# Finer interleaving of the layer-norm transposes, the value/router projection and the attention value products on the scalar and tensor engines

A Trainium2 kernel in raw Bass, reviewed for correctness before it was run.

## The reference

~~~python
import numpy as np
import jax
import jax.numpy as jnp
def _softmax(x, axis=-1):
    return jax.nn.softmax(x, axis=axis)
def _gelu(x):
    return jax.nn.gelu(x, approximate=True)
def _silu(x):
    return jax.nn.silu(x)
def _sigmoid(x):
    return jax.nn.sigmoid(x)
def _layernorm(x, axis=-1, eps=1e-05):
    m = jnp.mean(x, axis=axis, keepdims=True)
    v = jnp.var(x, axis=axis, keepdims=True)
    return (x - m) / jnp.sqrt(v + eps)
def _scatter_add(tgt, idx, src, axis=0):
    return tgt.at[idx].add(src)
def _segment_sum(src, seg, n):
    return jax.ops.segment_sum(src, seg, n)
kernel_name = 'mk_prb_d1_jaxref_r8_58ccf2'
def setup_inputs(seed: int=0):
    np.random.seed(seed)
    _w = jnp.asarray
    def _L0_attn_setup():
        import jax, jax.numpy as jnp
        import numpy as np
        B, S, D = (2, 256, 256)
        N_HEADS, N_KV_HEADS = (16, 4)
        HEAD_DIM = D // N_HEADS
        def _apply_rope(xh, positions):
            Dh = xh.shape[-1]
            half = Dh // 2
            freqs = 1.0 / 10000.0 ** (jnp.arange(half, dtype=jnp.float32) / half)
            angles = positions[:, None].astype(jnp.float32) * freqs[None, :]
            cos, sin = (jnp.cos(angles), jnp.sin(angles))
            xp = xh.reshape(*xh.shape[:-1], half, 2)
            x0, x1 = (xp[..., 0], xp[..., 1])
            r0 = x0 * cos - x1 * sin
            r1 = x0 * sin + x1 * cos
            return jnp.stack([r0, r1], axis=-1).reshape(xh.shape)
        key = jax.random.key(seed)
        ks = jax.random.split(key, 5)
        x = jax.random.normal(ks[0], (B, S, D), dtype=jnp.float32)
        W_q = jax.random.normal(ks[1], (D, D), dtype=jnp.float32) * 0.02
        W_k = jax.random.normal(ks[2], (D, N_KV_HEADS * HEAD_DIM), dtype=jnp.float32) * 0.02
        W_v = jax.random.normal(ks[3], (D, N_KV_HEADS * HEAD_DIM), dtype=jnp.float32) * 0.02
        W_o = jax.random.normal(ks[4], (D, D), dtype=jnp.float32) * 0.02
        return {'x': x, 'W_q': W_q, 'W_k': W_k, 'W_v': W_v, 'W_o': W_o}
    _L0_attn_in = _L0_attn_setup()
    def _L0_ffn_setup():
        import jax, jax.numpy as jnp
        import numpy as np
        NUM_EXPERTS = 8
        TOP_K = 2
        HIDDEN = 256
        INTER = 256
        SWIGLU_LIMIT = 7.0
        BATCH, SEQ = (4, 256)
        key = jax.random.key(seed)
        k0, k1, k2, k3, k4 = jax.random.split(key, 5)
        x = jax.random.normal(k0, (BATCH, SEQ, HIDDEN), jnp.float32)
        Wr = jax.random.normal(k1, (HIDDEN, NUM_EXPERTS), jnp.float32) * 0.02
        Wg = jax.random.normal(k2, (NUM_EXPERTS, HIDDEN, INTER), jnp.float32) * 0.02
        Wu = jax.random.normal(k3, (NUM_EXPERTS, HIDDEN, INTER), jnp.float32) * 0.02
        Wd = jax.random.normal(k4, (NUM_EXPERTS, INTER, HIDDEN), jnp.float32) * 0.02
        return {'hidden_states': x, 'Wr': Wr, 'Wg': Wg, 'Wu': Wu, 'Wd': Wd}
    _L0_ffn_in = _L0_ffn_setup()
    _d = {'L0_attn_x': _L0_attn_in['x'], 'L0_attn_W_q': _L0_attn_in['W_q'], 'L0_attn_W_k': _L0_attn_in['W_k'], 'L0_attn_W_v': _L0_attn_in['W_v'], 'L0_attn_W_o': _L0_attn_in['W_o'], 'L0_ffn_Wr': _L0_ffn_in['Wr'], 'L0_ffn_Wg': _L0_ffn_in['Wg'], 'L0_ffn_Wu': _L0_ffn_in['Wu'], 'L0_ffn_Wd': _L0_ffn_in['Wd']}
    _x0 = _d['L0_attn_x']
    _d['L0_attn_x'] = jax.random.normal(jax.random.fold_in(jax.random.key(seed), 1), (2, 1024, 256), dtype=_x0.dtype)
    del _x0
    return _d
def reference(L0_attn_x, L0_attn_W_q, L0_attn_W_k, L0_attn_W_v, L0_attn_W_o, L0_ffn_Wr, L0_ffn_Wg, L0_ffn_Wu, L0_ffn_Wd):
    def _L0_attn_ref(x, W_q, W_k, W_v, W_o):
        import jax, jax.numpy as jnp
        import numpy as np
        B, S, D = (2, 256, 256)
        N_HEADS, N_KV_HEADS = (16, 4)
        HEAD_DIM = D // N_HEADS
        def _apply_rope(xh, positions):
            Dh = xh.shape[-1]
            half = Dh // 2
            freqs = 1.0 / 10000.0 ** (jnp.arange(half, dtype=jnp.float32) / half)
            angles = positions[:, None].astype(jnp.float32) * freqs[None, :]
            cos, sin = (jnp.cos(angles), jnp.sin(angles))
            xp = xh.reshape(*xh.shape[:-1], half, 2)
            x0, x1 = (xp[..., 0], xp[..., 1])
            r0 = x0 * cos - x1 * sin
            r1 = x0 * sin + x1 * cos
            return jnp.stack([r0, r1], axis=-1).reshape(xh.shape)
        b, s, d = x.shape
        positions = jnp.arange(s)
        rep = N_HEADS // N_KV_HEADS
        Q = (x @ W_q).reshape(b, s, N_HEADS, HEAD_DIM).transpose(0, 2, 1, 3)
        K = (x @ W_k).reshape(b, s, N_KV_HEADS, HEAD_DIM).transpose(0, 2, 1, 3)
        V = (x @ W_v).reshape(b, s, N_KV_HEADS, HEAD_DIM).transpose(0, 2, 1, 3)
        Qr = _apply_rope(Q, positions)
        K_rep = jnp.tile(K, (1, rep, 1, 1))
        V_rep = jnp.tile(V, (1, rep, 1, 1))
        Kr = _apply_rope(K_rep, positions)
        scores = jnp.einsum('bhqd,bhkd->bhqk', Qr, Kr) / HEAD_DIM ** 0.5
        weights = jax.nn.softmax(scores, axis=-1)
        out = jnp.einsum('bhqk,bhkd->bhqd', weights, V_rep)
        out = out.transpose(0, 2, 1, 3).reshape(b, s, d)
        return out @ W_o
    def _L0_ffn_ref(hidden_states, Wr, Wg, Wu, Wd):
        import jax, jax.numpy as jnp
        import numpy as np
        NUM_EXPERTS = 8
        TOP_K = 2
        HIDDEN = 256
        INTER = 256
        SWIGLU_LIMIT = 7.0
        BATCH, SEQ = (4, 256)
        router_logits = jnp.einsum('bsh,he->bse', hidden_states, Wr)
        topk_logits, selected = jax.lax.top_k(router_logits, TOP_K)
        router_probs = jax.nn.softmax(topk_logits, axis=-1)
        out = jnp.zeros_like(hidden_states)
        for e in range(NUM_EXPERTS):
            w_e = jnp.where(selected == e, router_probs, 0.0).sum(axis=-1, keepdims=True)
            g = jnp.einsum('bsh,hi->bsi', hidden_states, Wg[e])
            g = jnp.clip(jax.nn.silu(g), -SWIGLU_LIMIT, SWIGLU_LIMIT)
            u = jnp.einsum('bsh,hi->bsi', hidden_states, Wu[e])
            h = jnp.einsum('bsi,ih->bsh', g * u, Wd[e])
            out = out + h * w_e
        return out
    x = L0_attn_x
    xn = _layernorm(x, axis=-1)
    x = x + _L0_attn_ref(xn, L0_attn_W_q, L0_attn_W_k, L0_attn_W_v, L0_attn_W_o) + _L0_ffn_ref(xn, L0_ffn_Wr, L0_ffn_Wg, L0_ffn_Wu, L0_ffn_Wd)
    return x
_drawn_inputs = setup_inputs
def setup_inputs(seed=0):
    import zlib
    import numpy as np
    out = dict(_drawn_inputs(seed))
    spreads = {}
    factors = {'L0_attn_W_q': 8.0,
     'L0_attn_W_k': 8.0,
     'L0_attn_W_v': 8.0,
     'L0_attn_W_o': 8.0,
     'L0_ffn_Wr': 5.458,
     'L0_ffn_Wg': 4.736,
     'L0_ffn_Wu': 4.683,
     'L0_ffn_Wd': 4.686}
    for name, (base, spread) in spreads.items():
        noise = np.random.default_rng([zlib.crc32(name.encode()), seed]).standard_normal(out[name].shape)
        drawn = base * np.exp(spread * noise) if base else spread * noise
        out[name] = jnp.asarray(drawn.astype(out[name].dtype))
    for name, factor in factors.items():
        out[name] = (out[name] * factor).astype(out[name].dtype)
    return out
~~~

## The kernel before

This version passed the check below.

Parts that the change does not touch are left out, as marked.

~~~python
import math
from contextlib import ExitStack
import numpy as np
import concourse.bass as bass
from concourse import mybir
F32 = mybir.dt.float32
F32R = mybir.dt.float32r
BF16 = mybir.dt.bfloat16
I32 = mybir.dt.int32
U32 = mybir.dt.uint32
ALU = mybir.AluOpType
ACT = mybir.ActivationFunctionType
X_AXIS = mybir.AxisListType.X
P = 128
HD = 16
LN_EPS = 1e-5
CLAMP = 7.0
FAR = 3.0e38
def build(nc, x, w_q, w_k, w_v, w_o, w_r, w_g, w_u, w_d, cos_t, sin_t, out):
    B, S, D = x.shape
    C = D // P
    NH = w_q.shape[1] // HD
    KV = w_k.shape[1] // HD
    R = NH // KV
    E, _, F = w_g.shape
    NT = B * S // P
    ST_T = S // P
    G = B * KV
    HALF = S // 2
    KT = S // P
    QT = HALF // P
    TB = 4
    STACK = 4 * HD
    QUART = HALF // 2
    NB = 4
    KCOLS = HALF + QUART
    SLOTS = 2 * NT + E - 1
    STEPS = R // 2 * QT
    NI = 4 * STEPS
    NTAKEN = 3 * STEPS
    NV = KV * HD + E
    SW = SLOTS + SLOTS % 2
# ... lines 43 to 46 left out
    q_hl = nc.dram_tensor("q_hl", [B, NH, 2 * HD, S], F32, kind="Internal").ap()
    k_hl = nc.dram_tensor("k_hl", [B, 2, 2, KV * HD, 2 * HALF], F32, kind="Internal").ap()
    xn_d = nc.dram_tensor("xn_d", [NT * P, D], F32, kind="Internal").ap()
    rows_out = nc.dram_tensor("rows_out", [SLOTS * P, D], F32, kind="Internal").ap()
    with ExitStack() as ctx:
        def sb(name, shape, dt=F32):
            return ctx.enter_context(nc.sbuf_tensor(name, shape, dt))
        def sem(name):
            return ctx.enter_context(nc.semaphore(name))
# ... lines 56 to 58 left out
        KC = KV // 2
# ... lines 60 to 65 left out
        wqk = sb("wqk", [P, C, (NH + KV) * HD])
        wvr = sb("wvr", [P, C, P])
        wo_s = sb("wo_s", [P, KV // 2, D])
        cos_s = sb("cos_s", [P, S])
# ... lines 70 to 75 left out
        raw_k = [sb(f"raw_k{m}", [KV * HD, HALF]) for m in range(2)]
        stats = [sb(f"stats{h}", [P, TB, 6]) for h in range(2)]
        mean_var = [sb(f"mean_var{h}", [P, TB, 2]) for h in range(2)]
        std = [sb(f"std{h}", [P, TB]) for h in range(2)]
        rstd = [sb(f"rstd{h}", [P, TB]) for h in range(2)]
        neg_shift = [sb(f"neg_shift{h}", [P, TB]) for h in range(2)]
        eps = sb("eps", [P, 1])
        v_all = sb("v_all", [P, NT, KV * HD])
# ... lines 84 to 147 left out
        rden = sb("rden", [P, HALF // 32])
        gain = [xn_t[0][:, i, :] for i in range(2)]
        larger = xn_t[1][:, 0, :]
        in_row = spare.bitcast(BF16)[:, 0:2 * NT * P].rearrange("p (n w) -> p n w", w=P)
        in_tile = rope_low[:, :, :].rearrange("p m q -> p (m q)").bitcast(BF16)[:, 0:2 * NT * 2 * SW].rearrange(
# ... lines 153 to 156 left out
        bank = [ctx.enter_context(nc.psum_tensor(f"bank{i}", [P, 1024], F32)) for i in range(4)]
        def half_bank(i):
            return bank[i // 2][:, 512 * (i % 2):512 * (i % 2) + 512]
        tr_ps = [half_bank(0), half_bank(1)]
        vr_ps = [half_bank(2 + k) for k in range(4)]
        pj_ps = {job: half_bank(i) for job, i in {(0, 0): 0, (0, 1): 1, (0, 2): 3, (2, 2): 6, (2, 0): 0, (2, 1): 1,
                                                  (1, 0): 4, (1, 1): 5, (3, 0): 6, (3, 1): 1}.items()}
# ... lines 164 to 189 left out
        xn_ready = sem("xn_ready")
        tr_ready = sem("tr_ready")
        xn_t_ready = sem("xn_t_ready")
        vr_ready = sem("vr_ready")
        vr_taken = sem("vr_taken")
        pj_ready = sem("pj_ready")
# ... lines 196 to 252 left out
        BLOCKS = 2 * B
        PARTS = [(k, m) for b in range(B) for k, m in ((2 * b, 2), (2 * b + 1, 2), (2 * b, 0), (2 * b, 1), (2 * b + 1, 0), (2 * b + 1, 1))]
        NP = len(PARTS)
        VECTOR_COS = (3, 5, 7, 9, 11)
        AHEAD = 2
        PART_SLOTS = (2, 4, 6, 8, 10, 12, 14, 16, 20, 24, 28, 32)
        KEYS_LOAD, FIRST_LOAD, SECOND_LOAD = 11, 12, 16
        LATE_LOADS = {22: (0,), 25: (1,), 28: (2, 3), 30: (4, 5)}
# ... lines 261 to 264 left out
        def projected(k, m):
            if m < 2:
                return xn_t[k][:, m, :]
            return rope_hi[k][:, :].bitcast(F32) if k < 2 else raw_k[k - 2]
        JOBS = [(0, 0), (0, 1), (0, 2), (2, 2), (2, 0), (2, 1), (1, 0), (1, 1), (3, 0), (3, 1)]
        COPIES = [(0, 0), (0, 1), (0, 2), (1, 2), (2, 0), (2, 1), (2, 2), (3, 2), (1, 0), (1, 1), (3, 0), (3, 1)]
# ... lines 271 to 278 left out
        FIRST_SHARED, SHARED = 16, 21
# ... lines 280 to 296 left out
        def _(sp):
            for k in range(2 * B):
                sp.dma_start(xs[:, k * TB:(k + 1) * TB, :], xt[:, k * TB:(k + 1) * TB, :]).then_inc(x_loaded[k], 16)
            wo_rows = w_o.rearrange("(r c s d) n -> r s d c n", r=R, s=2, d=HD)
            with sp.Fori(0, E) as e:
# ... lines 302 to 308 left out
            def store_part(q):
                k, m = PARTS[q]
                n, done = q % NB, qk_stored[q % NB]
                b, cols = k // 2, slice(k % 2 * HALF, (k % 2 + 1) * HALF)
                sp.wait_ge(lo_ready, q + 1)
                if m < 2:
# ... lines 315 to 317 left out
                else:
                    for u in range(2):
                        rows_u, cols_u = slice(KV * HD * u, KV * HD * (u + 1)), slice(HALF * u, HALF * (u + 1))
                        sp.dma_start(k_hl[b, k % 2, 0, :, cols_u], rope_hi[n][rows_u, :].bitcast(F32)).then_inc(done, 16)
                        sp.dma_start(k_hl[b, k % 2, 1, :, cols_u], rope_lo[n][rows_u, :].bitcast(F32)).then_inc(done, 16)
# ... lines 323 to 334 left out
            def load_ka(g, p):
                for half in range(2):
                    for j in range(2):
                        low, high = 2 * HD * j, STACK + 2 * HD * j
                        sp.dma_start(ka[p][low:low + 2 * HD, half, :].bitcast(F32),
                                     twice(g, j, half, slice(QUART, KCOLS))).then_inc(ka_loaded[p], 16)
                        sp.dma_start(ka[p][high:high + 2 * HD, half, :].bitcast(F32),
                                     twice(g, j, half, slice(0, HALF))).then_inc(ka_loaded[p], 16)
            def load_kb(g, p):
                for half in range(2):
                    for j in range(4):
                        sp.dma_start(kb[p][2 * HD * j:2 * HD * (j + 1), half, :].bitcast(F32),
                                     twice(g, j % 2, half, slice(HALF - P, 2 * HALF - P))).then_inc(kb_loaded[p], 16)
            def load_m(i):
                for n in range(4):
# ... lines 350 to 407 left out
        def _(pool):
# ... lines 409 to 417 left out
            pool.memset(eps[:, :], LN_EPS).then_inc(pool_made, 1)
            pool.memset(wvr[:, :, NV:], 0.0).then_inc(pool_made, 1)
            pool.iota(expert_no[:, :, :], pattern=[[0, 2 * NT], [1, E]], base=0, channel_multiplier=0,
                      allow_small_or_imprecise_dtypes=True).then_inc(pool_made, 1)
            pool.iota(limit[:, :, :], pattern=[[0, E], [P, NT]], base=0, channel_multiplier=0,
                      allow_small_or_imprecise_dtypes=True).then_inc(pool_made, 1)
            pool.iota(slot_no[:, :, :], pattern=[[1, SLOTS], [0, E]], base=0, channel_multiplier=0,
                      allow_small_or_imprecise_dtypes=True).then_inc(pool_made, 1)
            pool.iota(tile_first[:, :, :], pattern=[[0, 2], [P, NT], [0, 2]], base=0, channel_multiplier=0,
                      allow_small_or_imprecise_dtypes=True).then_inc(pool_made, 1)
            pool.iota(row_no[:, :], pattern=[[1, P]], base=0, channel_multiplier=0,
                      allow_small_or_imprecise_dtypes=True).then_inc(pool_made, 1)
            pool.iota(slot_row[:, :], pattern=[[1, SW]], base=0, channel_multiplier=0,
                      allow_small_or_imprecise_dtypes=True).then_inc(pool_made, 1)
            pool.memset(within[:, :, 1:], 1.0).then_inc(pool_made, 1)
            pool.memset(within[:, :, 0:1], 0.0).then_inc(pool_made, 1)
            pool.memset(starts[:, 0:1], 0.0).then_inc(pool_made, 1)
            pool.iota(partition_no[:, :], pattern=[[0, 1]], base=0, channel_multiplier=1,
                      allow_small_or_imprecise_dtypes=True).then_inc(pool_made, 1)
            for p in range(2):
                pool.memset(v_st[p][:, :, HD + 1:], 0.0).then_inc(pool_made, 1)
# ... lines 439 to 501 left out
                for k in range(2):
                    pool.tensor_scalar(y_got[k][:, :], y_got[k][:, :], gate[:, k, t:t + 1], None,
                                       ALU.mult).then_inc(mix, 1)
                pool.wait_ge(mix, 4 * t + 2)
                pool.tensor_tensor(y_got[0][:, :], y_got[0][:, :], y_got[1][:, :], ALU.add).then_inc(mix, 1)
                pool.wait_ge(mix, 4 * t + 3)
                pool.tensor_tensor(xs[:, t, :], xs[:, t, :], y_got[0][:, :], ALU.add).then_inc(mix, 1)
                pool.wait_ge(mix, 4 * t + 4)
            MIX_UNITS = 12
            for u in range(2 * G - 1):
                g, h = u // 2, u % 2
                pool.wait_ge(rden_ready, u + 1)
                if g % 2 == 0 and g:
                    pool.wait_ge(attn_ready, g - 1 + h)
                pool.tensor_tensor(side(o_n[h], g % 2), side(o_q, 0),
                                   rden[:, :].unsqueeze(2).to_broadcast([P, HALF // 32, HD]), ALU.mult).then_inc(divided, 1)
                if u < MIX_UNITS:
                    for t in range(u * NT // MIX_UNITS, (u + 1) * NT // MIX_UNITS):
                        mix_tile(t)
                if g % 2 and g < G - 1:
                    pool.wait_ge(attn_ready, g + h)
                    q0 = g // KV * S + h * HALF
                    pool.tensor_copy(attn_t[:, g % KV // 2, q0:q0 + HALF], o_t[h]).then_inc(o_t_free, 1)
                if h and g < G - 2:
                    pool.wait_ge(products_done, 2 * KT * (g + 1))
                    stage_v(g + 2, g % 2)
        @block.scalar
        def _(act):
            def by_chunk(w):
                return w.rearrange("(c p) n -> p c n", p=P)
            act.dma_start(wvr[:, :, 0:KV * HD], by_chunk(w_v)).then_inc(small_loaded, 16)
            act.dma_start(wvr[:, :, KV * HD:NV], by_chunk(w_r)).then_inc(small_loaded, 16)
            act.dma_start(wqk[:, :, 0:NH * HD], by_chunk(w_q)).then_inc(small_loaded, 16)
            act.dma_start(wqk[:, :, NH * HD:], by_chunk(w_k)).then_inc(small_loaded, 16)
            act.dma_start(cos_s[:, :], cos_t).then_inc(small_loaded, 16)
            act.dma_start(sin_s[:, :], sin_t).then_inc(small_loaded, 16)
            def copy_columns(k):
                for c in range(C):
                    act.wait_ge(tr_ready, C * k + c + 1)
                    act.activation(xn_t[k][:, c, :], tr_ps[c], ACT.Copy).then_inc(xn_t_ready, 1)
                act.wait_ge(xn_ready, 2 * (k + 1))
                act.dma_start(xn_d[k * TB * P:(k + 1) * TB * P, :].rearrange("(t p) d -> p t d", p=P),
                              xn[:, k * TB:(k + 1) * TB, :]).then_inc(xn_stored, 16)
            act.wait_ge(pool_made, 7)
            for k in range(2 * B):
                act.wait_ge(stats_ready, k + 1)
                act.activation(std[k % 2][:, :], mean_var[k % 2][:, :, 1], ACT.Sqrt, bias=eps[:, 0:1]).then_inc(std_ready, 1)
                act.wait_ge(shift_ready, k + 1)
                for j in range(TB // 2, TB):
                    last = act.activation(xn[:, k * TB + j, :], xs[:, k * TB + j, :], ACT.Identity,
                                          bias=neg_shift[k % 2][:, j:j + 1], scale=rstd[k % 2][:, j:j + 1])
                last.then_inc(xn_ready, 1)
                if k:
                    copy_columns(k - 1)
            copy_columns(2 * B - 1)
            act.wait_ge(diff_ready, 1)
            act.activation(gate_t[:, 1, :], gate_t[:, 0, :], ACT.Exp).then_inc(gate_exp, 1)
            def copy_projected(k, m):
                act.wait_ge(pj_ready, made(k, 2))
                if m < 2:
                    act.wait_ge(pj_ready, made(k, 1))
                    act.activation(projected(k, m), pj_ps[k, m], ACT.Copy).then_inc(pj_copied, 1)
                else:
                    rows_k = slice(KV * HD * (k % 2), KV * HD * (k % 2 + 1))
                    act.activation(projected(k, m)[0:KV * HD, :], pj_ps[k - k % 2, m][rows_k, :], ACT.Copy).then_inc(pj_copied, 1)
            expert_reg = act.alloc_register("act_expert")
            def take_weights(t):
                act.reg_load(expert_reg, slot_ei[0:1, bass.ds(t, 1)])
                e = act.snap(expert_reg, min_val=0, max_val=E - 1)
                act.activation(w_now[t % 2].rearrange("p c n -> p (c n)"),
                               wgu[:, e, :, :].rearrange("p c n -> p (c n)"), ACT.Copy).then_inc(weights_ready, 1)
            for k, m in COPIES[0:4]:
                copy_projected(k, m)
            act.wait_ge(hot_tile_ready, 1)
            act.activation(in_tile[:, :, 1, :], hot_tile, ACT.Copy, scale=partition_no[:, 0:1]).then_inc(in_tile_ready, 1)
            for k, m in COPIES[4:8]:
                copy_projected(k, m)
            act.wait_ge(experts_known, 1)
            act.wait_ge(experts_loaded, 16 * 3 * C * E)
            take_weights(0)
            def high_part(q):
                n = q % NB
                act.wait_ge(rope_done, q + 1)
                if q >= NB:
                    act.wait_ge(qk_stored[n], stored_before(q))
                act.activation(rope_hi[n][:, :], rope_a[n][:, :], ACT.Copy).then_inc(hi_ready, 1)
            def take_gain(v, k):
                act.wait_ge(mx_scored, scored(v, 4 * k))
                act.activation(gain[k % 2], max_bank(v, 4 * k), ACT.Relu).then_inc(gain_ready, 1)
            def first_gains(steps):
                for n in steps:
                    take_gain(n // STEPS, n % STEPS)
            def expert(t, i, last=False, beside=()):
                if not last:
                    act.wait_ge(xt_ready, t + 2)
                    act.activation(rows_t[1 - i].rearrange("p c n -> p (c n)"), xt_ps[1 - i],
                                   ACT.Copy).then_inc(rows_t_ready, 1)
                act.wait_ge(gu_ready, t + 1)
                act.activation(act_g[i], gu_ps[i][:, 0:F], ACT.Silu).then_inc(silu_ready, 1)
# ... lines 601 to 606 left out
            act.activation(rows_t[0].rearrange("p c n -> p (c n)"), xt_ps[0],
                           ACT.Copy).then_inc(rows_t_ready, 1)
            take_weights(1)
            def store_y(t, i):
# ... lines 611 to 623 left out
            store_y(SLOTS - 3, (SLOTS - 3) % 4)
            def exps(u, first=False, ahead=True):
                for kt in range(KT):
                    s = KT * u + kt
# ... lines 628 to 633 left out
                    if ahead:
                        take_gain(u + 2, kt)
            exps(0, True)
            for u in range(1, 2 * G):
                exps(u, ahead=u < 2 * G - 2)
        @block.vector
        def _(dve):
            dve.sem_inc(o_free, 1)
            for b in range(B):
                for h in range(2):
                    k = 2 * b + h
                    t0 = b * ST_T + h * TB
                    N_LN = 2
                    dve.wait_ge(x_loaded[k], 16)
                    if k >= 2:
                        dve.wait_ge(xn_ready, 2 * (k - 1))
                    for j in range(1 if k >= 2 else 0, TB):
                        last = nc.vector.bn_stats(stats[h][:, j, :], xs[:, t0 + j, :])
                    last.then_inc(dve_ln, 1)
                    dve.wait_ge(dve_ln, N_LN * k + 1)
                    for j in range(TB):
                        last = nc.vector.bn_aggr(mean_var[h][:, j, :], stats[h][:, j, :])
                    last.then_inc(stats_ready, 1)
                    if 1 <= k < 2 * B - 1:
                        dve.wait_ge(x_loaded[k + 1], 16)
                        if k >= 2:
                            dve.wait_ge(xn_ready, 2 * (k - 1))
                        nc.vector.bn_stats(stats[1 - h][:, 0, :], xs[:, t0 + TB, :])
                    dve.wait_ge(std_ready, k + 1)
                    nc.vector.reciprocal(rstd[h][:, :], std[h][:, :]).then_inc(dve_ln, 1)
                    dve.wait_ge(dve_ln, N_LN * k + 2)
                    dve.wait_ge(stats_ready, k + 1)
                    nc.vector.scalar_tensor_tensor(neg_shift[h][:, :], mean_var[h][:, :, 0], -1.0, rstd[h][:, :],
                                                   ALU.mult, ALU.mult).then_inc(shift_ready, 1)
                    for j in range(TB // 2):
                        last = nc.vector.tensor_scalar(xn[:, t0 + j, :], xs[:, t0 + j, :], mean_var[h][:, j, 0:1],
                                                       rstd[h][:, j:j + 1], ALU.subtract, ALU.mult)
                    last.then_inc(xn_ready, 1)
            for b in range(B):
                for h in range(2):
                    k = 2 * b + h
                    t0 = b * ST_T + h * TB
                    dve.wait_ge(vr_ready, k + 1)
                    vr = vr_ps[k].rearrange("p (t n) -> p t n", t=TB)
                    nc.vector.tensor_copy(logits[:, t0:t0 + TB, :], vr[:, :, KV * HD:NV]).then_inc(vr_taken, 1)
                    nc.vector.tensor_copy(v_all[:, t0:t0 + TB, :], vr[:, :, 0:KV * HD]).then_inc(vr_taken, 1)
            n_route = [0]
            def link(ins):
# ... lines 682 to 723 left out
            dve.wait_ge(xn_stored, 16 * 2 * B)
            dve.wait_ge(tr_ready, C * 2 * B)
            def in_pairs(a):
                return a.rearrange("p n (a b) -> p n a b", b=2)
# ... lines 728 to 736 left out
            for i in range(4):
                n = slice(8 * i, 8 * (i + 1))
                nc.vector.tensor_tensor(in_pairs(in_row[:, n, :]), of_number(place_row[:, n, :], P), of_column(row_no[:, :], 8),
                                        ALU.is_equal).then_inc(in_row_ready, 1)
# ... lines 741 to 810 left out
            def join_maxima(v, h):
                dve.wait_ge(mx_taken, taken(v + 1, 0))
                nc.vector.tensor_reduce(neg_mx[:, :], mx[h][:, :, :], X_AXIS, ALU.max, negate=True).then_inc(neg_mx_ready, 1)
            def split_maxima(v, h):
                neg = neg_mx[:, :].rearrange("p (s n) -> p s n", s=2)
# ... lines 816 to 907 left out
                    nc.vector.tensor_tensor(fin[t % 4], wo_ps[t % 3][:, 0:D], xs[:, t, :], ALU.add).then_inc(fin_ready, 1)
            dve.wait_ge(mix, 4 * NT)
            finish(0)
            turn_output(u)
            invert_sums(u)
            dve.wait_ge(divided, u + 1)
            nc.vector.transpose(attn_t[:, KC - 1, (B - 1) * S:(B - 1) * S + HALF], o_n[0]).then_inc(attn_ready, 1)
            finish(1)
            turn_output(u + 1)
            invert_sums(u + 1)
            dve.wait_ge(rden_ready, u + 2)
            nc.vector.tensor_tensor(side(o_n[1], 1), side(o_q, 0),
                                    rden[:, :].unsqueeze(2).to_broadcast([P, HALF // 32, HD]), ALU.mult).then_inc(divided, 1)
            dve.wait_ge(divided, u + 2)
            nc.vector.transpose(attn_t[:, KC - 1, (B - 1) * S + HALF:B * S], o_n[1]).then_inc(attn_ready, 1)
            finish(2)
        @block.tensor
        def _(pe):
            mm = nc.tensor.matmul
            pe.wait_ge(pool_made, 5)
            for _ in range(24):
                mm(idle_ps, ident[:, :], ident[:, :], start=True, stop=True)
            def columns(k):
                pe.wait_ge(xn_ready, 2 * (k + 1))
                for c in range(C):
                    if k:
                        pe.wait_ge(xn_t_ready, C * (k - 1) + c + 1)
                    for j in range(TB):
                        last = nc.tensor.transpose(tr_ps[c][:, j * P:(j + 1) * P],
                                                   xn[:, k * TB + j, c * P:(c + 1) * P], ident[:, :])
                    last.then_inc(tr_ready, 1)
            columns(0)
            for _ in range(10):
                mm(idle_ps, ident[:, :], ident[:, :], start=True, stop=True)
            pe.wait_ge(small_loaded, 16 * 6)
            pe.wait_ge(pool_made, 8)
            for k in range(2 * B):
                if k < 2 * B - 1:
                    columns(k + 1)
                pe.wait_ge(xn_t_ready, C * (k + 1))
                for j in range(TB):
                    for c in range(C):
                        last = mm(vr_ps[k][:, j * P:(j + 1) * P], xn_t[k][:, c, j * P:(j + 1) * P], wvr[:, c, :],
                                  start=(c == 0), stop=(c == C - 1))
                last.then_inc(vr_ready, 1)
            def project_block(k, m, chunks=range(C)):
                freed = {(2, 0): (0, 0), (2, 1): (0, 1), (3, 0): (3, 2), (3, 1): (2, 1)}.get((k, m))
                if freed is not None and chunks[0] == 0:
                    pe.wait_ge(pj_copied, copied(*freed))
                for c in chunks:
                    if m < 2:
                        last = mm(pj_ps[k, m], wqk[:, c, m * P:(m + 1) * P], xn_t[k][:, c, :],
                                  start=(c == 0), stop=(c == C - 1))
                    else:
                        for i in range(2):
                            last = mm(pj_ps[k, m][KV * HD * i:KV * HD * (i + 1), :], wqk[:, c, m * P:m * P + KV * HD],
                                      xn_t[k + i][:, c, :], start=(c == 0), stop=(c == C - 1), skip_group_check=True)
                if chunks[-1] == C - 1:
                    last.then_inc(pj_ready, 1)
            project_block(*JOBS[0])
            project_block(*JOBS[1])
            pe.wait_ge(vr_taken, 4 * B)
            project_block(*JOBS[2], [0])
            pe.wait_ge(choices_ready, 1)
            hot = onehot[:, :, :, :].rearrange("p k t e -> p e (k t)")
            mm(total_ps.rearrange("p (e n) -> p e n", e=E), ones_b[:, :], hot, start=True, stop=True).then_inc(counts_ready, 1)
            mm(rank_ps.rearrange("p (e n) -> p e n", e=E), earlier[:, :], hot, start=True, stop=True).then_inc(counts_ready, 1)
            project_block(*JOBS[2], [1])
            for k, m in JOBS[3:7]:
                project_block(k, m)
            pe.wait_ge(in_tile_ready, 2)
            for n in range(2 * NT):
                if n % 8 == 0:
                    pe.wait_ge(in_row_ready, n // 8 + 1)
                last = mm(inverse_ps, in_row[:, n, :], in_tile[:, n, :, :].rearrange("p s w -> p (s w)"),
                          start=(n == 0), stop=(n == 2 * NT - 1))
            last.then_inc(inverse_ready, 1)
            for k, m in JOBS[7:9]:
                project_block(k, m)
            project_block(*JOBS[9], [0])
            def score_first(v, q, p, k):
                i, j, rows = 4 * k, k // QT, slice(k % QT * P, (k % QT + 1) * P)
                if v or k:
                    pe.wait_ge(mx_taken, taken(v, 3 * k - 1))
                low, high = max_bank(v, i), max_bank(v, i + 1)
                mm(low.rearrange("p (c n) -> p c n", c=2), qs[q][0:STACK, j, rows], ka[p][0:STACK, :, QUART:HALF],
                   start=True, stop=True).then_inc(mx_scored, 1)
                mm(high.rearrange("p (c n) -> p c n", c=2), qs[q][STACK:P, j, rows], ka[p][STACK:P, :, 0:QUART],
                   start=True, stop=True).then_inc(mx_scored, 1)
            def score_high(v, q, p, k, waited=False):
                i, j, rows = 4 * k + 2, k // QT, slice(k % QT * P, (k % QT + 1) * P)
                if (v or k) and not waited:
                    pe.wait_ge(mx_taken, taken(v, 3 * k))
                mm(max_bank(v, i).rearrange("p (c n) -> p c n", c=2), qs[q][STACK:P, j, rows], ka[p][STACK:P, :, QUART:HALF],
                   start=True, stop=True).then_inc(mx_scored, 1)
            def score_low(v, q, p, k):
                i, j, rows = 4 * k + 3, k // QT, slice(k % QT * P, (k % QT + 1) * P)
                pe.wait_ge(gain_ready, STEPS * v + k + 1)
                mm(max_bank(v, i).rearrange("p (c n) -> p c n", c=2), qs[q][0:STACK, j, rows], ka[p][0:STACK, :, 0:QUART],
                   start=True, stop=True).then_inc(mx_scored, 1)
            def score_second(v, q, p, k, waited=False):
                if (v or k) and not waited:
                    pe.wait_ge(mx_taken, taken(v, 3 * k))
                pe.wait_ge(gain_ready, STEPS * v + k + 1)
                score_high(v, q, p, k, True)
                score_low(v, q, p, k)
            def first_step(n):
                v, k = n // STEPS, n % STEPS
                if k == 0:
                    pe.wait_ge(q_loaded[v], 64)
                i, j, rows = 4 * k, k // QT, slice(k % QT * P, (k % QT + 1) * P)
                for m, (half, keys) in enumerate(((slice(0, STACK), slice(QUART, HALF)), (slice(STACK, P), slice(0, QUART)),
                                                  (slice(STACK, P), slice(QUART, HALF)), (slice(0, STACK), slice(0, QUART)))):
                    if n and m == 0:
                        pe.wait_ge(gain_ready, n)
                    elif n:
                        pe.wait_ge(mx_taken, 3 * (n - 1) + m)
                    mm(max_bank(v, i + m).rearrange("p (c n) -> p c n", c=2), qs[v][half, j, rows], ka[0][half, :, keys],
                       start=True, stop=True).then_inc(mx_scored, 1)
            expert_reg = [pe.alloc_register(f"expert{i}") for i in range(4)]
            def load_expert(t, i):
# ... lines 1029 to 1035 left out
            def gate_up(t, i):
                pe.wait_ge(weights_ready, t + 1)
                pe.wait_ge(rows_t_ready, t + 1)
                for f in range(2 * F // P):
                    for c in range(C):
                        last = mm(gu_ps[i % 2][:, f * P:(f + 1) * P], w_now[i % 2][:, c, f * P:(f + 1) * P], rows_t[i % 2][:, c, :],
                                  start=(c == 0), stop=(c == C - 1))
                last.then_inc(gu_ready, 1)
            def down(t, i, y=None):
# ... lines 1045 to 1048 left out
                for c in range(C):
                    last = mm(y_ps[i % 2] if y is None else y, act_h[i % 2][:, c * P:(c + 1) * P], wdn[:, e, c, :],
                              start=(c == 0), stop=(c == C - 1))
                last.then_inc(y_ready, 1)
# ... lines 1053 to 1071 left out
            to_columns(0, 0)
            project_block(*JOBS[9], [1])
            for t in range(SLOTS):
                if t == FIRST_SHARED:
                    pe.wait_ge(stacks_padded, 5)
                    pe.wait_ge(pj_copied, len(COPIES))
                    pe.wait_ge(ka_loaded[0], 128)
                expert(t, t % 4, 16 * ((t + 1) // 4 + 1), beside=shared_with(t))
            down(SLOTS - 1, (SLOTS - 1) % 4, last_y_ps)
            def scores(q, v, p, kt, s, j, banks=None, parts=(0, 1)):
                if s is not None and parts[0] == 0:
                    pe.wait_ge(exp_done, 2 * (s - 1) + j + 1)
                out = [st_ps[j][:, i * HALF:(i + 1) * HALF] for i in range(2)]
                half = [slice(STACK * i, STACK * (i + 1)) for i in range(2)]
                first = (0, 2, 3, 1)[kt % QT]
                keys = slice(first * P, (first + 1) * P)
                if kt % QT == 0:
                    for i in parts:
                        mm(out[i], ones_r[half[i], :], ms[v][half[i], j, :], start=True, stop=False)
                for i in parts:
                    if i == 1 and banks is not None:
                        pe.wait_ge(mx_taken, banks)
                    last = mm(out[i], kb[p][half[i], kt // QT, keys], qs[q][half[i], j, :], start=False, stop=True, skip_group_check=kt % QT > 0)
                if parts[-1] == 1:
                    last.then_inc(st_ready, 1)
            def values(p, kt, s, u, columns=slice(0, HALF)):
                if columns.start == 0:
                    pe.wait_ge(exp_done, 2 * (s + 1))
                    if kt == 0:
                        pe.wait_ge(o_free, u + 1)
                for r in range(R):
                    last = mm(o_ps[32 * r:32 * (r + 1), columns], v_st[p][:, key_block(kt), :], probs[kt % 2][:, r, columns],
                              start=(kt == 0 and columns.start == 0), stop=(kt == KT - 1), skip_group_check=True)
                if columns.stop == HALF:
                    last.then_inc(products_done, 1)
            def values_between(q, kv, p, kt, s, u, score):
                values(p, kt, s, u, slice(0, P))
                scores(q, kv, p, kt + 1, s + 1, 1, None, (0,))
                score_high(*score)
                score_low(*score)
                scores(q, kv, p, kt + 1, s + 1, 1, None, (1,))
                values(p, kt, s, u, slice(P, HALF))
            def values_behind(q, kv, p, s, u, score):
                scores(q, kv, p, 1, s + 1, 1, None, (0,))
                score_high(*score)
                score_low(*score)
                scores(q, kv, p, 1, s + 1, 1, None, (1,))
                if u % 2 == 0:
                    pe.wait_ge(v_staged, u // 2 + 1)
                values(p, 0, s, u)
            pe.wait_ge(kb_loaded[0], 128)
            pe.wait_ge(m_loaded[0], 64)
            pe.wait_ge(mx_taken, taken(2, 0))
            scores(0, 0, 0, 0, None, 0)
            pe.wait_ge(y_copied, SLOTS)
            scores(0, 0, 0, 0, None, 1)
            def project_tile(t, chunks):
                for c in chunks:
                    if c == 0:
                        if t >= 3:
                            pe.wait_ge(fin_ready, t - 2)
                        if t == 0:
                            pe.wait_ge(wo_loaded, 16 * 2 * R)
                            pe.wait_ge(o_t_free, 2 + 2 * (G - 2) // 2)
                            pe.wait_ge(mx_taken, taken(2 * G, 0))
                    if c == KC - 1 and t == KT:
                        pe.wait_ge(attn_ready, G - 1)
                    if c == KC - 1 and t == KT + QT:
                        pe.wait_ge(attn_ready, G)
                    last = mm(wo_ps[t % 3][:, 0:D], attn_t[:, c, t * P:(t + 1) * P], wo_s[:, c, :],
                              start=(c == 0), stop=(c == KC - 1))
                if chunks[-1] == KC - 1:
                    last.then_inc(wo_ready, 1)
            def project(n, kt):
                jobs = [(t, c) for t in out_tiles(n) for c in range(KC)]
                for t, c in jobs[len(jobs) * kt // KT:len(jobs) * (kt + 1) // KT]:
                    project_tile(t, [c])
            def group(g, p, last):
                for h in range(2):
                    u = 2 * g + h
                    ahead = 2 * (1 - p) + h
                    for kt in range(KT):
# ... lines 1154 to 1180 left out
                        if not last:
                            score_second(u + 2, ahead, 1 - p, kt, True)
                        if last:
                            project(h, kt)
                        if h == 0 and kt == 0:
                            pe.wait_ge(v_staged, g + 1)
                        values(p, kt, s, u)
            for g in range(G):
                group(g, g % 2, g == G - 1)
# ... lines 1190 to 1203 left out
NAMES = ["L0_attn_x", "L0_attn_W_q", "L0_attn_W_k", "L0_attn_W_v", "L0_attn_W_o",
         "L0_ffn_Wr", "L0_ffn_Wg", "L0_ffn_Wu", "L0_ffn_Wd"]
def kernel(**inputs):
# ... lines 1207 to 1212 left out
    args = [nc.dram_tensor(n, a.shape, F32, kind="ExternalInput").ap() for n, a in arrays.items()]
    out = nc.dram_tensor("out", arrays["in_L0_attn_x"].shape, F32, kind="ExternalOutput").ap()
# ... lines 1215 to 1218 left out
~~~

## The change

The scalar engine now copies each block's two column chunks out of PSUM one at a time, the first of them while it would otherwise wait for the next block's shift. The tensor engine starts the value and router projection of a block as soon as chunk 0 has been copied, transposes the next block, then adds chunk 1. In the attention loop, the first slice of the value products moves behind the high score matmul, so that the scores are issued earlier.

~~~diff
--- before.py
+++ after.py
@@ -534,27 +534,32 @@
             act.dma_start(wqk[:, :, 0:NH * HD], by_chunk(w_q)).then_inc(small_loaded, 16)
             act.dma_start(wqk[:, :, NH * HD:], by_chunk(w_k)).then_inc(small_loaded, 16)
             act.dma_start(cos_s[:, :], cos_t).then_inc(small_loaded, 16)
             act.dma_start(sin_s[:, :], sin_t).then_inc(small_loaded, 16)
-            def copy_columns(k):
-                for c in range(C):
-                    act.wait_ge(tr_ready, C * k + c + 1)
-                    act.activation(xn_t[k][:, c, :], tr_ps[c], ACT.Copy).then_inc(xn_t_ready, 1)
+            def copy_columns(k, c):
+                act.wait_ge(tr_ready, C * k + c + 1)
+                act.activation(xn_t[k][:, c, :], tr_ps[c], ACT.Copy).then_inc(xn_t_ready, 1)
+            def store_normed(k):
                 act.wait_ge(xn_ready, 2 * (k + 1))
                 act.dma_start(xn_d[k * TB * P:(k + 1) * TB * P, :].rearrange("(t p) d -> p t d", p=P),
                               xn[:, k * TB:(k + 1) * TB, :]).then_inc(xn_stored, 16)
             act.wait_ge(pool_made, 7)
             for k in range(2 * B):
                 act.wait_ge(stats_ready, k + 1)
                 act.activation(std[k % 2][:, :], mean_var[k % 2][:, :, 1], ACT.Sqrt, bias=eps[:, 0:1]).then_inc(std_ready, 1)
+                if k:
+                    copy_columns(k - 1, 0)
                 act.wait_ge(shift_ready, k + 1)
                 for j in range(TB // 2, TB):
                     last = act.activation(xn[:, k * TB + j, :], xs[:, k * TB + j, :], ACT.Identity,
                                           bias=neg_shift[k % 2][:, j:j + 1], scale=rstd[k % 2][:, j:j + 1])
                 last.then_inc(xn_ready, 1)
                 if k:
-                    copy_columns(k - 1)
-            copy_columns(2 * B - 1)
+                    copy_columns(k - 1, 1)
+                    store_normed(k - 1)
+            for c in range(C):
+                copy_columns(2 * B - 1, c)
+            store_normed(2 * B - 1)
             act.wait_ge(diff_ready, 1)
             act.activation(gate_t[:, 1, :], gate_t[:, 0, :], ACT.Exp).then_inc(gate_exp, 1)
             def copy_projected(k, m):
                 act.wait_ge(pj_ready, made(k, 2))
@@ -940,17 +945,20 @@
             for _ in range(10):
                 mm(idle_ps, ident[:, :], ident[:, :], start=True, stop=True)
             pe.wait_ge(small_loaded, 16 * 6)
             pe.wait_ge(pool_made, 8)
+            def values_logits(k, c):
+                pe.wait_ge(xn_t_ready, C * k + c + 1)
+                for j in range(TB):
+                    last = mm(vr_ps[k][:, j * P:(j + 1) * P], xn_t[k][:, c, j * P:(j + 1) * P], wvr[:, c, :],
+                              start=(c == 0), stop=(c == C - 1), skip_group_check=True)
+                if c == C - 1:
+                    last.then_inc(vr_ready, 1)
             for k in range(2 * B):
+                values_logits(k, 0)
                 if k < 2 * B - 1:
                     columns(k + 1)
-                pe.wait_ge(xn_t_ready, C * (k + 1))
-                for j in range(TB):
-                    for c in range(C):
-                        last = mm(vr_ps[k][:, j * P:(j + 1) * P], xn_t[k][:, c, j * P:(j + 1) * P], wvr[:, c, :],
-                                  start=(c == 0), stop=(c == C - 1))
-                last.then_inc(vr_ready, 1)
+                values_logits(k, 1)
             def project_block(k, m, chunks=range(C)):
                 freed = {(2, 0): (0, 0), (2, 1): (0, 1), (3, 0): (3, 2), (3, 1): (2, 1)}.get((k, m))
                 if freed is not None and chunks[0] == 0:
                     pe.wait_ge(pj_copied, copied(*freed))
@@ -1104,11 +1112,11 @@
                               start=(kt == 0 and columns.start == 0), stop=(kt == KT - 1), skip_group_check=True)
                 if columns.stop == HALF:
                     last.then_inc(products_done, 1)
             def values_between(q, kv, p, kt, s, u, score):
-                values(p, kt, s, u, slice(0, P))
                 scores(q, kv, p, kt + 1, s + 1, 1, None, (0,))
                 score_high(*score)
+                values(p, kt, s, u, slice(0, P))
                 score_low(*score)
                 scores(q, kv, p, kt + 1, s + 1, 1, None, (1,))
                 values(p, kt, s, u, slice(P, HALF))
             def values_behind(q, kv, p, s, u, score):
~~~

## The check

The check is the build for the chip, then a run in the instruction-level simulator with its race detector on. The run must end, and the outputs must be finite and agree with the reference within bounds. The ways it can end:

A. it passes
B. a data race: two accesses to the same memory (SBUF, PSUM or DRAM) that nothing orders, a PSUM bank conflict among them
C. a semaphore race: a wait that different increments can meet, or an increment or clear that is not ordered with a wait and can change what the wait sees
D. deadlock or hang: instructions wait on each other for ever, whether the build finds the cycle, the simulator stops, or the run times out
E. NaN or inf turns up in an output or on the way
F. wrong values: finite, but they differ from the reference by more than the check allows
G. a read of memory that was never written or still holds another tile's data, or an access out of bounds
H. the build refuses the kernel: no space, an operand or instruction that the hardware rules do not allow, or a check of the builder such as low-precision accumulation
I. the chip stops the program with an error

## The review, before the run

Sizes: B=2, S=1024, D=256, so C=2, TB=4, NT=16 and there are four blocks of 512 tokens. `vr_ps[k]` is `half_bank(2 + k)`: 512 fp32 per partition, exactly one 2 KiB PSUM bank. NV = 64 + 8 = 72.

**Scalar order and counts (safe).** `xn_t_ready` still rises in the order (0,0), (0,1), (1,0), and so on. The wait `C * k + c + 1` therefore names the right copy. `tr_ready` is unchanged.

**Deadlock in the block loop (none found).**
- In trip k, `copy_columns(k - 1, 0)` needs `columns(k - 1)`. That needs `xn_ready` at 2k, which trip k-1 completes.
- `columns(k - 1)` now follows `values_logits(k - 2, 0)`, which needs `xn_t_ready` at 2(k-2)+1. The scalar engine supplies that in trip k-1 before its last `xn_ready`.
- The Vector engine waits for `std_ready`, which is issued before the moved copy.

**`xn_ready` from two engines (safe).** Vector's increment for k+1 needs `std_ready` k+2, which follows Scalar's increment for k. Scalar's for k+1 needs `shift_ready` k+2, which follows Vector's for k.

**Transpose banks (safe).** `columns(k)` still waits `C * (k - 1) + c + 1` before rewriting `tr_ps[c]`. The transposes between the two halves of `values_logits` go to half banks 0 and 1, while the projections use 2 to 5.

**`store_normed` (safe).** It has the same wait and the same 16 per block. `xn_stored` still reaches 64.

**`values_between` (safe).** The moved `values(..., slice(0, P))` increments nothing, because only `columns.stop == HALF` signals. Its `exp_done` wait of 2(s+1) equals the one the preceding `scores(..., s + 1, 1, None, (0,))` makes. `score_high` writes a maxima bank, not `o_ps`.

**Vector reads of `vr_ps` (ordered).** `vr_ready` is raised on the last matmul of c=1, j=3, and the tensor engine completes matmuls in order.

**Least trusted: accumulation in `values_logits`.** The old loop was j outside, c inside: each 128-column group opened and closed before the next. The new code runs all four j at c=0, then all four at c=1, with `start=(c == 0)` on every j. Four groups are thus open at once in one bank, over the same 128 partitions.

The Trainium skill's "PSUM — Partial Sum Buffer" says that a starting matmul clears the written-bits over the whole 2 KiB bank in every quadrant it writes. A non-starting matmul overwrites wherever the bit is clear. Worked out for one block:
- c=0, j=0 sets the bits of columns 0–127.
- j=1 clears the bank's bits and sets only 128–255. j=2 and j=3 do the same for their columns.
- After c=0 only columns 384–511 are marked; the data of the other three remain, unmarked.
- c=1, j=0, 1, 2 have `start=False` on clear bits, so they replace the chunk-0 partial sums.
- c=1, j=3 adds correctly.

Three of four tiles per block, 12 of 16 overall, hold only the second 128 features' contribution to V and the router logits. This covers 1536 of 2048 tokens. Attention outputs, top-2 choices and gates all change by far more than rounding. Everything stays finite.

`skip_group_check=True` turns off the group check that might have objected. Its use in `project_block` is different: those halves start at partitions 0 and 64, in separate quadrants. `values` shows the safe idiom: `start=(kt == 0 and columns.start == 0)` would start only on the first slice and let later columns overwrite cleared bits. Here that would be `start=(c == 0 and j == 0)`.

No semaphore or race rule catches this, since all these matmuls are on one in-order engine and on one row tile. The simulator follows the written-bits, so it should reproduce the loss.

Chances: A 7%, B 2%, C 1%, D 2%, E 1%, F 84%, G 1%, H 2%, I 0%.

Forecast: F

## The result

The version gave wrong values.

~~~text
output 0 (2, 1024, 256): relative error 6.115e-01 (under 2e-2 is asked for); farthest at (1, 613, 171): -2.9820690155029297 for -19.174007415771484
~~~

## The repair

A later version passed the same check. Against the failing version:

~~~diff
--- before.py
+++ after.py
@@ -944,19 +944,19 @@
             columns(0)
             for _ in range(10):
                 mm(idle_ps, ident[:, :], ident[:, :], start=True, stop=True)
             pe.wait_ge(small_loaded, 16 * 6)
             pe.wait_ge(pool_made, 8)
             def values_logits(k, c):
                 pe.wait_ge(xn_t_ready, C * k + c + 1)
                 for j in range(TB):
                     last = mm(vr_ps[k][:, j * P:(j + 1) * P], xn_t[k][:, c, j * P:(j + 1) * P], wvr[:, c, :],
-                              start=(c == 0), stop=(c == C - 1), skip_group_check=True)
+                              start=(c == 0 and j == 0), stop=(c == C - 1), skip_group_check=True)
                 if c == C - 1:
                     last.then_inc(vr_ready, 1)
             for k in range(2 * B):
                 values_logits(k, 0)
                 if k < 2 * B - 1:
                     columns(k + 1)
                 values_logits(k, 1)
             def project_block(k, m, chunks=range(C)):
                 freed = {(2, 0): (0, 0), (2, 1): (0, 1), (3, 0): (3, 2), (3, 1): (2, 1)}.get((k, m))
~~~

## Why

**The fault.** In the failing version `values_logits` runs the four tiles of a block at `c = 0`, then the same four at `c = 1`. Every `c = 0` matmul carries `start=(c == 0)`. All four write 128-column slices of `vr_ps[k]`, which is `half_bank(2 + k)`: 512 fp32 per partition, one PSUM bank. Each output covers all 128 partitions.

The Trainium skill's "PSUM — Partial Sum Buffer" says that a starting matmul clears the written-bits, but not the data, of the whole bank in the quadrants it writes. A later non-starting matmul adds where the bit is set and overwrites where it is clear.

**The sequence for one block:**
- `c = 0, j = 0` marks columns 0–127.
- `c = 0, j = 1` clears the bank's bits and marks 128–255. `j = 2` and `j = 3` do the same for their own slices, so after the pass only 384–511 is marked.
- `c = 1, j = 0, 1, 2` have `start=False` on clear bits and replace the chunk-0 sums.
- `c = 1, j = 3` finds its bits set and adds.

So 12 of the 16 tiles keep only the second 128 features' share of V and of the router logits. Wrong V rows spread through attention to tokens of every tile, and wrong logits change expert choices and gates. Nothing becomes infinite, so the comparison is the first thing to object, with `relative error 6.115e-01`. The farthest element, position 613 of batch 1, lies in block 3 at offset 101, which is tile `j = 0`, one of the lost tiles. That agrees with the account but does not prove it, since attention mixes tokens.

**Why the earlier version passed.** It had `j` outside and `c` inside. Each slice received both chunks before the next start cleared the bits, and cleared bits do not harm a sum that is already complete.

**The repair.** It changes one expression, to `start=(c == 0 and j == 0)`. The first matmul clears the bank's bits over all four quadrants. `j = 1, 2, 3` at `c = 0` find clear bits, overwrite whatever the bank held and set their bits. At `c = 1` all four slices are marked and all four add. The bank then holds both chunks, so this is a cure and not a silencing of the check. It depends on the `j = 0, c = 0` matmul staying first in its bank.

**What has nothing to do with it.** The repair keeps the split `copy_columns` and `store_normed`, the transposes placed between the two halves, the moved `values(p, kt, s, u, slice(0, P))`, and `skip_group_check=True`. The passing run contains all of them.

**Not settled.** No run shows whether the group check would have objected to the failing version without `skip_group_check=True`. How the error divides between attention and the experts is also not shown.

## On a chip

Yes: by the skill page on PSUM, measured on trn2, a second start in the same bank and quadrants makes the earlier group's next matmul overwrite its partial sum, and no error is raised. A chip would therefore give wrong numbers silently; this kernel was not run on one.

## The review in hindsight

The review forecast F and named the cause and the cure. The deciding step was to write out the written-bits after each start: "After c=0 only columns 384–511 are marked". It took the group order from the swapped loops and the bank size from `half_bank`, then compared the new code with `values`, which starts only where `columns.start == 0`.

Its proposed `start=(c == 0 and j == 0)` is the repair that passed. It also kept apart two uses of `skip_group_check=True`: in `project_block` the halves sit in separate quadrants, while here all four slices share the same partitions. The parts it called safe (the scalar order, the transposes between the halves, the moved value slice) are all present in the passing version.

## What to carry to other kernels

When the loops around accumulating matmuls are swapped or split, list which groups share a PSUM bank and quadrants and are open at the same time. On trn2, unless a VectorE memset has set the region to 0.0 and no matmul there starts, among groups open at once in one bank and quadrant, only the first matmul issued there may start, and its start has to cover the quadrants that the later groups write; groups on other columns should begin without a start and overwrite cleared bits. Where `skip_group_check=True` is added, track the written-bits matmul by matmul by hand: the failing version carried that flag and was caught only by comparison with the reference.
